# A change to a kernel

A Trainium2 kernel in raw Bass. Each change is traced through the code before it is run; then its result is given, and at the end why.

## The inputs

From the reference program:

~~~python
kernel_name = 'mk_conv_preact_d2_conv_nchw64_8ecc4f'
_drawn_inputs = setup_inputs
def setup_inputs(seed: int = 0):
    np.random.seed(seed)
    _w = jnp.asarray
    def _rec_inputs():
        import jax
        import jax.numpy as jnp
        _gk = jax.random.key(seed)
        x = -0.000125 + 0.9999 * jax.random.normal(jax.random.fold_in(_gk, 1), (8, 64, 256, 256), jnp.float32)
        return x
    x = _rec_inputs()
    def _L0_conv_setup():
        import jax, jax.numpy as jnp
        import numpy as np
        from jax import lax
        KERNEL = 3
        STRIDE = 1
        PADDING = 1
        DILATION = 1
        key = jax.random.key(seed)
        k1, k2, k3, k4, k5 = jax.random.split(key, 5)
        B, C, H, W = (8, 64, 256, 256)
        x = jax.random.normal(k1, (B, C, H, W), dtype=jnp.float32)
        depthwise_weights = jax.random.normal(k2, (C, 1, KERNEL, KERNEL), dtype=jnp.float32)
        pointwise_weights = jax.random.normal(k3, (C, C, 1, 1), dtype=jnp.float32)
        attention_weights = jax.random.normal(k4, (C, C), dtype=jnp.float32)
        global_attention_weight = jax.random.normal(k5, (C, C), dtype=jnp.float32)
        return {'x': x, 'depthwise_weights': depthwise_weights, 'pointwise_weights': pointwise_weights, 'attention_weights': attention_weights, 'global_attention_weight': global_attention_weight}
    _L0_conv_all = _L0_conv_setup()
    _L0_conv_in = {k: v for k, v in _L0_conv_all.items() if k in ('depthwise_weights', 'pointwise_weights', 'attention_weights', 'global_attention_weight', )}
    del _L0_conv_all
    def _L1_conv_setup():
        import jax, jax.numpy as jnp
        import numpy as np
        from jax import lax
        B, CIN, COUT, K, H, W = (32, 64, 64, 3, 160, 160)
        STRIDE, PAD = (1, 1)
        key = jax.random.key(seed)
        kx, kw = jax.random.split(key)
        x = jax.random.normal(kx, (B, CIN, H, W), dtype=jnp.float32)
        fan_in, fan_out = (CIN * K * K, COUT * K * K)
        std = float(np.sqrt(2.0 / (fan_in + fan_out)))
        w = jax.random.normal(kw, (COUT, CIN, K, K), dtype=jnp.float32) * std
        return {'x': x, 'w': w}
    _L1_conv_all = _L1_conv_setup()
    _L1_conv_in = {k: v for k, v in _L1_conv_all.items() if k in ('w', )}
    del _L1_conv_all
    return {
        "x": x,
        "L0_conv_depthwise_weights": _L0_conv_in["depthwise_weights"],
        "L0_conv_pointwise_weights": _L0_conv_in["pointwise_weights"],
        "L0_conv_attention_weights": _L0_conv_in["attention_weights"],
        "L0_conv_global_attention_weight": _L0_conv_in["global_attention_weight"],
        "L1_conv_w": _L1_conv_in["w"],
    }
def setup_inputs(seed=0):
    import zlib
    import numpy as np
    out = dict(_drawn_inputs(seed))
    spreads = {}
    factors = {}
    for name, (base, spread) in spreads.items():
        noise = np.random.default_rng([zlib.crc32(name.encode()), seed]).standard_normal(out[name].shape)
        drawn = base * np.exp(spread * noise) if base else spread * noise
        out[name] = jnp.asarray(drawn.astype(out[name].dtype))
    for name, factor in factors.items():
        out[name] = (out[name] * factor).astype(out[name].dtype)
    return out
~~~

## The kernel

This version passes the check below. Parts that the changes do not touch are left out, as marked.

~~~python
from contextlib import ExitStack
import concourse.bass as bass
import numpy as np
from concourse import mybir
F32 = mybir.dt.float32
F16 = mybir.dt.float16
I16 = mybir.dt.int16
I32 = mybir.dt.int32
ALU = mybir.AluOpType
ACT = mybir.ActivationFunctionType
AX = mybir.AxisListType
RMAX = bass.bass_isa.ReduceOp.max
ds = bass.ds
C = 64
G = 4
HOME = 5
RSTAT = 4
LEAD = 6
SLOTS = 16
PIECES = 16
EPS = 1e-5
PACK = 1536.0
MAGIC = 12582912.0
XSCALE = 64.0
WEXP = 2.0 ** 14
class Chunk:
    def __init__(self, v, off):
        self.i = 4 * v + off
        self.par = off % 2
        self.q = off % 4
        self.half = 2 * v + off // 2
    def at(self, *numbers):
        return isinstance(self.i, int) and self.i in numbers
def conv_preact(nc, x, att, gatt, pwT, dw, w1T, w1n, ident, same_group, members, out):
    NB, _, H, W = x.shape
    NP = H // 2
    NC = NP // G
    NH = NC // 2
    NS = NC - RSTAT
    HW = W // 2
    PW = W + 2
    HPW = HW + 2
    CE = G * W
    NPIECE = NC // PIECES if NC % PIECES == 0 else 1
    NPIECES = NC // NPIECE
# ... lines 46 to 48 left out
    x4 = x.rearrange("b c (q s) w -> b c q (s w)", s=G)
    def place(par, i):
        if isinstance(i, int) and i < HOME:
            return (par * HOME + i) * CE
        return (i + HOME) * CE
    def taken(par, ch):
        at = place(par, ch.i)
        if ch.at(0):
            return [(at, 0, G + 1)]
        if ch.at(HOME - 1):
            return [(at + W, 1, G - 1), (place(par, HOME), G, 1)]
        if ch.at(NC - 1):
            return [(at + W, 1, G - 1)]
        return [(at + W, 1, G)]
    def kept(ch):
        if ch.at(0):
            return [(SLOTS - 1, 0, 1), (0, 1, G)]
        return [(G * ch.q, 1, G - 1 if ch.at(NC - 1) else G)]
    def buf(ch, j):
        return G * ch.par + j
    HEAD = [(0, None), (1, 0), (None, 1), (None, 2), (2, 3), (None, 4), (None, 5), (3, 6), (None, 7), (4, 8),
            (None, 9), (5, 10), (None, 11), (6, 12), (7, 13), (8, 14), (9, 15)]
    LOOP = (4, 7)
    LAST = [(u - LEAD, u) for u in range(4 * LOOP[1], NC)] + [(a, None) for a in range(NC - LEAD, NC)]
    with ExitStack() as ctx:
        def sb(name, shape, dt):
            return ctx.enter_context(nc.sbuf_tensor(name, shape, dt))
        def sem(name):
            return ctx.enter_context(nc.semaphore(name))
        psA = ctx.enter_context(nc.psum_tensor("psA", [128, 2, CE], F32))
        psB = ctx.enter_context(nc.psum_tensor("psB", [128, 2, CE // 2], F32))
        psS = ctx.enter_context(nc.psum_tensor("psS", [128, 512], F32))
        ring = sb("ring", [128, (NC + HOME) * CE], F32)
        stats_x = sb("stats_x", [128, 2, CE], F32)
        xc = sb("xc", [128, 2 * G + 1, W], F32)
        xn = sb("xn", [128, 2 * G + 1, W], F16)
        xh = sb("xh", [128, SLOTS, PW], F16)
        xl = sb("xl", [128, SLOTS, PW], F16)
        sg = sb("sg", [128, 2 * G + 1, PW], F16)
# ... lines 88 to 97 left out
        dwt = sb("dwt", [128, 9], F32)
        xflat = xc[:].rearrange("p a w -> p (a w)")
        W0f = xflat[:, 0:768].rearrange("p (d k m) -> p d k m", d=3, k=4)
        W0t = xflat[:, 768:1536].rearrange("p (d k m) -> p d k m", d=3, k=4)
        rflat = rnd[:].rearrange("p a g w -> p (a g w)")
        w1m = rflat[:, 0:9 * C]
        attx, expd = (rflat[0:C, (9 + 2 * k) * C:(11 + 2 * k) * C].rearrange("p (a c) -> p a c", a=2)
                      for k in range(2))
        nflat = xn[:].rearrange("p a w -> p (a w)").bitcast(F32)
        pwt, idt, GT = (nflat[0:C, k * C:(k + 1) * C] for k in range(3))
        MT = nflat[:, 3 * C:4 * C]
        U2, soft = (nflat[0:C, k * C:(k + 2) * C].rearrange("p (a c) -> p a c", a=2) for k in (4, 6))
        w1t = pk[:].rearrange("p s w -> p (s w)")[:, 0:2 * 9 * C].bitcast(F32).rearrange("p (t c) -> p t c", t=9)
        w1s = suma[:].rearrange("p g w -> p (g w)").bitcast(F16)[:, 0:9 * C].rearrange("p (t c) -> p t c", t=9)
        magic = sb("magic", [128, 1], F32)
        wst = sb("wst", [128, 8], F32)
        aggr = sb("aggr", [128, 2], F32)
        aggr4 = sb("aggr4", [128, 2, 4], F32)
        st4 = sb("st4", [128, 3, 4], F32)
        st = sb("st", [128, 12], F32)
        early = sb("early_sqrt", [C, 1], F32)
        spare = sb("spare", [128, 1], F32)
        mean0 = sb("mean0", [128, 1], F32)
        rstd0 = sb("rstd0", [128, 1], F32)
        mean1 = sb("mean1", [128, 1], F32)
        nmean1 = sb("nmean1", [128, 1], F32)
        osc = sb("osc", [128, 1], F32)
        wmean = sb("wmean", [128, 1], F32)
        w_in = sem("w_in")
        piece_in = [sem(f"piece_in{p}") for p in range(NPIECES)]
        ld = [sem("ring_load_even"), sem("ring_load_odd")]
        lds = [sem("stats_load_even"), sem("stats_load_odd")]
        stored = [sem("store_even"), sem("store_odd")]
        chain = sem("vector_chain")
        stats_chain = sem("stats_chain")
        mean_chain = sem("mean_chain")
        pz = sem("pool_zeroed")
        exps = sem("exps")
        w1sign = sem("w1sign")
        prep_mm = sem("weight_matmuls")
        mt_rdy = sem("mt_ready")
        w0_blocks = sem("w0_blocks")
        abs_rdy = sem("abs_ready")
        amax_rdy = sem("amax_ready")
        scale_rdy = sem("scale_ready")
        w0_rdy = sem("w0_ready")
        amax_all = sem("amax_all")
        w_rdy = sem("weights_ready")
        gt_rdy = sem("gt_ready")
        u_rdy = sem("u_ready")
        bn_done = sem("bn_done")
        bnr_done = sem("bn_of_ring_done")
        xc_rdy = sem("xc_ready")
        xn_rdy = sem("xhigh_plain_ready")
        xh_rdy = sem("xhigh_ready")
        xl_rdy = sem("xlow_ready")
        a_mm = sem("a_products")
        a_post = sem("a_added")
        straight_left = sem("straight_left_bank")
        cross_left = sem("crossing_left_bank")
        sign_left = sem("crossing_left_signs")
        bank_turns = sem("bank_turns")
        sum_rdy = sem("sum_ready")
        avg_rdy = sem("avg_ready")
        mean1_rdy = sem("mean1_ready")
        sg_rdy = sem("signs_ready")
        pk_rdy = sem("packed_ready")
        b_mm = sem("b_products")
        rnd_rdy = sem("rounded_ready")
# ... lines 167 to 172 left out
        LO, HI = (0, C), (C, 128)
        block = ctx.enter_context(nc.Block())
        @block.sync
        def _(sp):
            def load_chunk(img, ch, freed=None):
                n = (img - 1) * NH + ch.half
                if not (isinstance(n, int) and n < 1):
                    sp.wait_ge(ld[ch.par], 32 * n)
                if freed is not None:
                    sp.wait_ge(stored[ch.par], 32 * freed)
                at = place(img % 2, ch.i)
                for r in range(2):
                    sp.dma_start(ring[64 * r:64 * r + 64, ds(at, CE)],
                                 xv[img, r, :, ds(ch.i * G, G), :]).then_inc(ld[ch.par], 16)
            def load_stats(img, ch):
                n = (img - 1) * NS + ch.i - RSTAT
                if not (isinstance(n, int) and n < 2):
                    sp.wait_ge(bn_done, n - 1)
                for r in range(2):
                    sp.dma_start(stats_x[64 * r:64 * r + 64, ch.par, :],
                                 x4[img, :, ds(2 * ch.i + r, 1), :]).then_inc(lds[ch.par], 16)
            def store_chunk(img, ch):
                sp.wait_ge(y_rdy, img * NC + ch.i + 1)
                n = img * NH + ch.half
                if not ch.at(0, 1):
                    sp.wait_ge(stored[ch.par], 32 * n)
                at = place(img % 2, ch.i)
                for r in range(2):
                    sp.dma_start(ov[img, r, :, ds(ch.i * G, G), :],
                                 ring[64 * r:64 * r + 64, ds(at, CE)]).then_inc(stored[ch.par], 16)
            def wait_stored(img, ch):
                sp.wait_ge(stored[ch.par], 32 * (img * NH + ch.half + 1))
            def load_piece(p):
                for r in range(2):
                    lo, hi = p * NPIECE, (p + 1) * NPIECE
                    for a, b in ((lo, min(hi, HOME)), (max(lo, HOME), hi)):
                        if a < b:
                            sp.dma_start(ring[64 * r:64 * r + 64, ds(place(0, a), (b - a) * CE)],
                                         xv[0, r, :, a * G:b * G, :]).then_inc(piece_in[p], 16)
            weights = ((attx[:, 0, :], att), (attx[:, 1, :], gatt), (pwt, pwT), (idt, ident),
                       (grp[:], same_group), (member[:], members), (dwt[0:C], dw), (dwt[C:128], dw),
                       (w1t[0:C], w1T), (w1t[C:128], w1T), (w1m[0:C, :], w1n), (w1m[C:128, :], w1n))
            for k, (dst, src) in enumerate(weights):
                sp.dma_start(dst, src).then_inc(w_in, 16)
                if k % 4 == 3:
                    load_piece(k // 4)
            for p in range(len(weights) // 4, NPIECES):
                load_piece(p)
            for i in range(HOME):
                load_chunk(1, Chunk(0, i))
            for i in range(RSTAT, 2 * RSTAT):
                load_stats(1, Chunk(0, i))
            with sp.Fori(2, NC // 4) as v:
                for q in range(4):
                    load_stats(1, Chunk(v, q))
            def turn(b, u, stats):
                if u.back2 is not None:
                    load_chunk(b + 1, u.back2, b * NH + u.back2.half + 1)
                if stats and u.ahead is not None:
                    load_stats(b + 2, u.ahead)
                if u.back1 is not None:
                    store_chunk(b, u.back1)
            class Around:
                def __init__(self, v, u):
                    static = isinstance(v, int)
                    self.back1 = Chunk(v, u - 1) if not static or u >= 1 else None
                    self.back2 = Chunk(v, u - 2) if not static or u - 2 >= HOME else None
                    self.ahead = Chunk(v, u - 6) if not static or u - 6 >= RSTAT + 2 else None
            def image(b, stats):
                if stats:
                    load_stats(b + 2, Chunk(0, RSTAT))
                    load_stats(b + 2, Chunk(0, RSTAT + 1))
                for u in range(4 * LOOP[0]):
                    turn(b, Around(0, u), stats)
                with sp.Fori(*LOOP) as v:
                    for q in range(4):
                        turn(b, Around(v, q), stats)
                for u in range(4 * LOOP[1], NC + 1):
                    turn(b, Around(0, u), stats)
                if stats:
                    load_stats(b + 2, Chunk(0, 27))
                load_chunk(b + 1, Chunk(0, NC - 1), (b + 1) * NH)
                if stats:
                    load_stats(b + 2, Chunk(0, 28))
                    load_stats(b + 2, Chunk(0, 29))
                    load_chunk(b + 2, Chunk(0, 0))
                    load_chunk(b + 2, Chunk(0, 1))
                    load_stats(b + 2, Chunk(0, 30))
                    load_stats(b + 2, Chunk(0, 31))
                    for i in range(2, HOME):
                        load_chunk(b + 2, Chunk(0, i))
            with sp.Fori(0, NB - 2) as b:
                image(b, True)
            image(NB - 2, False)
            for i in range(8):
                store_chunk(NB - 1, Chunk(0, i))
            with sp.Fori(2, NC // 4) as v:
                for q in range(4):
                    store_chunk(NB - 1, Chunk(v, q))
            wait_stored(NB - 1, Chunk(0, NC - 2))
            wait_stored(NB - 1, Chunk(0, NC - 1))
        @block.gpsimd
        def _(pool):
            for edge in (0, PW - 1):
                nc.gpsimd.memset(xh[:, :, edge:edge + 1], 0.0).then_inc(pz, 1)
                nc.gpsimd.memset(xl[:, :, edge:edge + 1], 0.0).then_inc(pz, 1)
                nc.gpsimd.memset(sg[:, :, edge:edge + 1], 0.0).then_inc(pz, 1)
            nc.gpsimd.memset(magic[:], MAGIC).then_inc(pz, 1)
            pool.wait_ge(amax_rdy, 1)
            nc.gpsimd.partition_all_reduce(wst[:, 1:2], wst[:, 0:1], 128, RMAX).then_inc(amax_all, 1)
            pool.wait_ge(w0_rdy, 2)
            nc.gpsimd.tensor_tensor(W0[:, 1], W0t, W0[:, 0], ALU.subtract).then_inc(w_rdy, 1)
            def low_part(img, ch):
                n = img * NC + ch.i
                pool.wait_ge(xn_rdy, n + 1)
                for slot, j, rows in kept(ch):
                    k = buf(ch, j)
                    ins = nc.gpsimd.tensor_tensor(xl[:, slot:slot + rows, 1:W + 1], xc[:, k:k + rows],
                                                  xn[:, k:k + rows], ALU.subtract)
                ins.then_inc(xl_rdy, 1)
            def image(img):
                for i in range(4):
                    low_part(img, Chunk(0, i))
                with pool.Fori(1, NC // 4 - 1) as v:
                    for q in range(4):
                        low_part(img, Chunk(v, q))
                for i in range(NC - 4, NC):
                    low_part(img, Chunk(0, i))
            image(0)
            with pool.Fori(0, NB - 1) as b:
                image(b + 1)
        @block.scalar
        def _(act):
            for k in range(2):
                act.wait_ge(chain, 4)
                nc.scalar.activation(expd[:, k, :], attx[:, k, :], ACT.Exp, bias=small[:, k, 1:2],
                                     accum_out=small[:, k, 2:3]).then_inc(exps, 1)
            act.wait_ge(w_in, 16 * 12)
            nc.scalar.activation(w1s, w1t, ACT.Sign).then_inc(w1sign, 1)
            act.wait_ge(exps, 2)
            nc.scalar.activation(early[:], small[:, 1, 2:3], ACT.Sqrt)
            act.wait_ge(w1sign, 1)
            for (p0, p1), rows in ((LO, (1, 0, 2)), (HI, (2, 1, 0))):
                for k, dy in enumerate(rows):
                    ins = nc.scalar.activation(W1[p0:p1, :, k, :], w1s[p0:p1, 3 * dy:3 * dy + 3, :], ACT.Copy)
            ins.then_inc(w_rdy, 1)
            act.wait_ge(mt_rdy, 1)
            for (p0, p1), rows in ((LO, (2, 1, 1, 0)), (HI, (1, 0, 2, 1))):
                for k, dy in enumerate(rows):
                    for dx in range(3):
                        ins = nc.scalar.activation(W0f[p0:p1, dx, k, :], MT[p0:p1, :], ACT.Copy,
                                                   scale=dwt[p0:p1, 3 * dy + dx:3 * dy + dx + 1])
            ins.then_inc(w0_blocks, 1)
            act.wait_ge(w0_blocks, 1)
            nc.scalar.activation(W0t, W0f, ACT.Abs).then_inc(abs_rdy, 1)
            act.wait_ge(scale_rdy, 1)
            nc.scalar.activation(W0t, W0f, ACT.Copy, scale=wst[:, 5:6]).then_inc(w0_rdy, 1)
            nc.scalar.activation(W0[:, 0], W0f, ACT.Copy, scale=wst[:, 5:6]).then_inc(w0_rdy, 1)
            act.wait_ge(pz, 7)
            def high_part(img, ch):
                n = img * NC + ch.i
                act.wait_ge(xc_rdy, n + 1)
                if not (isinstance(n, int) and n < 3):
                    act.wait_ge(a_mm, n - 2)
                k0 = buf(ch, 0 if ch.at(0) else 1)
                k1 = buf(ch, G if ch.at(NC - 1) else G + 1)
                nc.scalar.activation(xn[:, k0:k1], xc[:, k0:k1], ACT.Copy).then_inc(xn_rdy, 1)
                for (i0, i1), (o0, o1) in ((LO, HI), (HI, LO)):
                    for slot, j, rows in kept(ch):
                        k = buf(ch, j)
                        ins = nc.scalar.activation(xh[o0:o1, slot:slot + rows, 1:W + 1], xc[i0:i1, k:k + rows],
                                                   ACT.Copy)
                ins.then_inc(xh_rdy, 1)
            def signs(img, ch):
                n = img * NC + ch.i
                if ch.at(0):
                    act.wait_ge(mean1_rdy, img + 1)
                elif not ch.at(1):
                    act.wait_ge(pk_rdy, n - 1)
                for at, j, rows in taken(img % 2, ch):
                    k = buf(ch, j)
                    ins = nc.scalar.activation(sg[:, k:k + rows, 1:W + 1], ring[:, ds(at, rows * W)], ACT.Sign,
                                               bias=nmean1[:, 0:1])
                ins.then_inc(sg_rdy, 1)
            def round_b(img, ch):
                n = img * NC + ch.i
                act.wait_ge(b_mm, n + 1)
                if not ch.at(0, 1):
                    act.wait_ge(y_rdy, n - 1)
                nc.scalar.activation(rnd[:, ch.par], psB[:, ch.par], ACT.Identity, bias=magic[:, 0:1],
                                     scale=1.0 / PACK).then_inc(rnd_rdy, 1)
            def square_root(img):
                act.wait_ge(var_rdy, img + 1)
                nc.scalar.activation(st[:, 6:7], st[:, 5:6], ACT.Sqrt).then_inc(sqrt_rdy, 1)
            square_root(0)
            for i in range(4):
                high_part(0, Chunk(0, i))
            with act.Fori(1, NC // 4 - 1) as v:
                for q in range(4):
                    high_part(0, Chunk(v, q))
            for i in range(NC - 4, NC):
                high_part(0, Chunk(0, i))
            square_root(1)
            high_part(1, Chunk(0, 0))
            def steps(b, order):
                for (a, u), (a1, u1) in zip(order, order[1:]):
                    if u1 is not None and u1 > 0:
                        signs(b, Chunk(0, u1))
                    if a1 is not None and a1 > 1:
                        high_part(b + 1, Chunk(0, a1))
                    if u is not None:
                        round_b(b, Chunk(0, u))
            def image(b, stats):
                high_part(b + 1, Chunk(0, 1))
                signs(b, Chunk(0, 0))
                steps(b, HEAD + [(4 * LOOP[0] - LEAD, 4 * LOOP[0])])
                with act.Fori(*LOOP) as v:
                    for q in range(4):
                        signs(b, Chunk(v, q + 1))
                        high_part(b + 1, Chunk(v, q - LEAD + 1))
                        round_b(b, Chunk(v, q))
                steps(b, LAST)
                if stats:
                    square_root(b + 2)
                    high_part(b + 2, Chunk(0, 0))
            with act.Fori(0, NB - 2) as b:
                image(b, True)
            image(NB - 2, False)
            last = NB - 1
            signs(last, Chunk(0, 0))
            for u in range(4):
                signs(last, Chunk(0, u + 1))
                round_b(last, Chunk(0, u))
            with act.Fori(1, NC // 4 - 1) as v:
                for q in range(4):
                    signs(last, Chunk(v, q + 1))
                    round_b(last, Chunk(v, q))
            for u in range(NC - 4, NC):
                if u < NC - 1:
                    signs(last, Chunk(0, u + 1))
                round_b(last, Chunk(0, u))
        @block.tensor
        def _(pe):
# ... lines 416 to 421 left out
            def mean_average(count):
                pe.wait_ge(sum_rdy, count)
                pe.matmul(psS[:, 0:1], grp[:], st[:, 0:1], start=True, stop=True).then_inc(avg_rdy, 1)
            def gather_stats(img):
                pe.wait_ge(aggr_rdy, img + 1)
                pe.matmul(psS[:, 0:8], grp[:], aggr4[:].rearrange("p a k -> p (a k)"), start=True,
                          stop=True).then_inc(gath_rdy, 1)
            def columns(ch, first, pairs, width):
                slot = (G * ch.q + first - 1) % SLOTS
                cut = min(pairs, SLOTS - slot)
                out = [(slot, cut, 0, cut * width)]
                if cut < pairs:
                    out.append((0, pairs - cut, cut * width, pairs * width))
                return out
            def above_of(ch, g):
                if ch.at(0) and g == 0:
                    return [(SLOTS - 1, 1, W, 2 * W)]
                return columns(ch, 2 * g - 1, 2, W)
            def below_of(ch, g):
                below = columns(ch, 2 * g + 1, 2, W)
                if ch.at(NC - 1) and g == 1:
                    return [(below[0][0], 1, 0, W)]
                return below
            def piece(out0, src0, bank, weights, src, places, width, start, stop):
                for k, (slot, rows, c0, c1) in enumerate(places):
                    mm = pe.matmul(bank[out0:out0 + C, c0:c1], weights[src0:src0 + C, :],
                                   src[src0:src0 + C, slot:slot + rows, width[0]:width[0] + width[1]],
                                   start=start and k == 0, stop=stop and k + 1 == len(places))
                return mm
            def pair(cross, bank, src, dx, width, low, high, start, stop):
                piece(0, C if cross else 0, bank, low[0], src, low[1], (dx, width), start, stop)
                return piece(C, 0 if cross else C, bank, high[0], src, high[1], (dx, width), start, stop)
            def own(ch, g, part, dx, cross, start, stop=False):
                high = part < 2
                src = xh if high else xl
                at = columns(ch, 2 * g, 2, W)
                blk = 0 if high else 2
                wt = W0[:, part % 2, dx]
                return pair(cross, psA[:, ch.par, 2 * W * g:2 * W * g + 2 * W], src, dx, W,
                            (wt[:, blk, :], at), (wt[:, blk + 1, :], at), start, stop)
            def beside(ch, g, part, dx, stop=False):
                bank = psA[:, ch.par, 2 * W * g:2 * W * g + 2 * W]
                wt = W0[:, part % 2, dx]
                if part < 2:
                    return pair(False, bank, xh, dx, W, (wt[:, 3, :], above_of(ch, g)),
                                (wt[:, 2, :], below_of(ch, g)), False, stop)
                return pair(True, bank, xl, dx, W, (wt[:, 1, :], above_of(ch, g)),
                            (wt[:, 0, :], below_of(ch, g)), False, stop)
            def sign_own(ch, dx, cross, start, stop=False):
                at = columns(ch, 0, G, HW)
                return pair(cross, psB[:, ch.par], pk, dx, HW, (W1[:, dx, 0, :], at), (W1[:, dx, 1, :], at),
                            start, stop)
            def sign_beside(ch, dx):
                above = columns(ch, -1, G, HW)
                if ch.at(0):
                    above = [(SLOTS - 1, 1, HW, 2 * HW), (0, 2, 2 * HW, G * HW)]
                below = columns(ch, 1, G, HW)
                if ch.at(NC - 1):
                    below = [(below[0][0], G - 1, 0, (G - 1) * HW)]
                return pair(True, psB[:, ch.par], pk, dx, HW, (W1[:, dx, 2, :], above), (W1[:, dx, 2, :], below),
                            False, False)
            def bank_free(sem, count):
                pe.wait_ge(sem, count)
                pe.sem_inc(bank_turns, 1)
            def straight(img, a, u, k):
                n = None if a is None else img * NC + a.i
                if a is not None and k < 30:
# ... lines 489 to 491 left out
                    if j == 12 and g == 0:
                        pe.wait_ge(xl_rdy, n + 1)
                        pe.sem_inc(bank_turns, 1)
                    if j < 6:
# ... lines 496 to 510 left out
            def crossing(img, a, u, k):
                n = None if a is None else img * NC + a.i
                if a is not None and (k < 12 or 18 <= k < 30):
# ... lines 514 to 516 left out
                    if k == 6:
                        pe.wait_ge(xl_rdy, n + 1)
                        pe.sem_inc(bank_turns, 1)
                    if j < 6:
# ... lines 521 to 534 left out
            def step(img, a, u, between=None):
                if a is not None:
                    n = img * NC + a.i
                    pe.wait_ge(xh_rdy, n + 1)
                    if not (isinstance(n, int) and n < 2):
                        pe.wait_ge(a_post, n - 1)
                    pe.sem_inc(bank_turns, 1)
                for k in range(33):
# ... lines 543 to 550 left out
                    if between is not None and k == 14:
                        between()
            def steps(b, order, stats):
                for a, u in order:
                    between = None
                    if a == 0:
                        between = lambda: mean_average(b + 1)
                    if a == NC - 2 and stats:
                        between = lambda: gather_stats(b + 2)
                    step(b + 1, None if a is None else Chunk(0, a), None if u is None else Chunk(0, u), between)
# ... lines 561 to 567 left out
            for i in range(NC - 4, NC):
                step(0, Chunk(0, i), None, (lambda: gather_stats(1)) if i == NC - 2 else None)
            def image(b, stats):
                steps(b, HEAD, False)
                with pe.Fori(*LOOP) as v:
                    for q in range(4):
                        step(b + 1, Chunk(v, q - LEAD), Chunk(v, q))
                steps(b, LAST, stats)
# ... lines 576 to 587 left out
        def _(dve):
            done = [0]
            def link(ins):
                done[0] += 1
                ins.then_inc(chain, 1)
                dve.wait_ge(chain, done[0])
            def bn_tuples(src, s):
                for g in range(CE // 512):
                    ins = nc.vector.bn_stats(bnt[:, ds(2 * s + g, 1), :].rearrange("p a s -> p (a s)"),
                                             src[:, 512 * g:512 * g + 512])
                return ins
            def stats_piece(p):
                lo, hi = p * NPIECE, (p + 1) * NPIECE
                dve.wait_ge(piece_in[p], 32 * (2 if lo < HOME < hi else 1))
                for i in range(lo, hi):
                    at = place(0, i)
                    ins = bn_tuples(ring[:, at:at + CE], i)
                return ins
# ... lines 606 to 613 left out
            for k in range(2):
                link(nc.vector.reciprocal(small[:, k, 3:4], small[:, k, 2:3]))
                ins = nc.vector.tensor_scalar(soft[:, k, :], expd[:, k, :], small[:, k, 3:4], None, ALU.mult)
            ins.then_inc(gt_rdy, 1)
            stats_piece(3)
            dve.wait_ge(prep_mm, 1)
# ... lines 620 to 634 left out
            dve.wait_ge(amax_all, 1)
            link(nc.vector.tensor_scalar(wst[:, 2:3], wst[:, 1:2], 1e-30, None, ALU.max))
            link(nc.vector.tensor_scalar(wst[:, 3:4].bitcast(I32), wst[:, 2:3].bitcast(I32), 0x7F800000, None,
                                         ALU.bitwise_and))
            link(nc.vector.reciprocal(wst[:, 4:5], wst[:, 3:4]))
            nc.vector.tensor_scalar(wst[:, 5:6], wst[:, 4:5], WEXP, None, ALU.mult).then_inc(scale_rdy, 1)
            nc.vector.tensor_scalar(osc[:], wst[:, 3:4], 1.0 / (WEXP * XSCALE), None, ALU.mult)
            for p in range(8, NPIECES):
                ins = stats_piece(p)
            class Steps:
                def __init__(self, sem, each, img, k=0):
                    self.sem, self.count = sem, img * each + k
                def link(self, ins):
                    self.count = self.count + 1
                    ins.then_inc(self.sem, 1)
                    dve.wait_ge(self.sem, self.count)
            STATS_STEPS = 14
            def landed(img, ch):
                dve.wait_ge(ld[ch.par], 32 * ((img - 1) * NH + ch.half + 1))
            def stats_chunk(img, ch):
                if ch.at(*range(RSTAT)):
                    landed(img, ch)
                    at = place(img % 2, ch.i)
                    bn_tuples(ring[:, ds(at, CE)], ch.i).then_inc(bnr_done, 1)
                    return
                dve.wait_ge(lds[ch.par], 32 * ((img - 1) * (NS // 2) + ch.half - RSTAT // 2 + 1))
                bn_tuples(stats_x[:, ch.par, :], ch.i).then_inc(bn_done, 1)
            def stats_parts(img):
                steps = Steps(stats_chain, STATS_STEPS, img)
                if not (isinstance(img, int) and img == 0):
                    dve.wait_ge(bn_done, img * NS)
                    dve.wait_ge(bnr_done, img * RSTAT)
                nc.vector.memset(spare[:], 0.0)
                steps.link(nc.vector.bn_aggr(aggr[:], bnt[:].rearrange("p n s -> p (n s)")))
                nc.vector.tensor_scalar(aggr4[:, 0, :], member[:], aggr[:, 0:1], None, ALU.mult)
                nc.vector.tensor_scalar(aggr4[:, 1, :], member[:], aggr[:, 1:2], None,
                                        ALU.mult).then_inc(aggr_rdy, 1)
            def stats_of_group(img):
                dve.wait_ge(gath_rdy, img + 1)
                steps = Steps(stats_chain, STATS_STEPS, img, 1)
                steps.link(nc.vector.reduce_sum(st[:, 1:2], psS[:, 0:4], AX.X))
                steps.link(nc.vector.tensor_scalar(st[:, 2:3], st[:, 1:2], 0.25, None, ALU.mult))
                steps.link(nc.vector.tensor_scalar(st4[:, 0, :], psS[:, 0:4], st[:, 2:3], None, ALU.subtract))
                steps.link(nc.vector.tensor_tensor(st4[:, 1, :], st4[:, 0, :], st4[:, 0, :], ALU.mult))
                steps.link(nc.vector.tensor_tensor(st4[:, 2, :], st4[:, 1, :], psS[:, 4:8], ALU.add))
                steps.link(nc.vector.reduce_sum(st[:, 3:4], st4[:, 2, :], AX.X))
                nc.vector.tensor_scalar(st[:, 5:6], st[:, 3:4], 0.25, EPS, ALU.mult, ALU.add).then_inc(var_rdy, 1)
                if not (isinstance(img, int) and img == 0):
                    dve.wait_ge(xc_rdy, img * NC)
                steps.link(nc.vector.tensor_copy(mean0[:], st[:, 2:3]))
                dve.wait_ge(sqrt_rdy, img + 1)
                steps.link(nc.vector.reciprocal(st[:, 7:8], st[:, 6:7]))
                steps.link(nc.vector.tensor_tensor(st[:, 8:9], st[:, 5:6], st[:, 7:8], ALU.mult))
                steps.link(nc.vector.tensor_tensor(st[:, 9:10], st[:, 8:9], st[:, 7:8], ALU.mult))
                steps.link(nc.vector.tensor_scalar(st[:, 10:11], st[:, 9:10], -0.5, 1.5, ALU.mult, ALU.add))
                steps.link(nc.vector.tensor_tensor(st[:, 11:12], st[:, 10:11], st[:, 7:8], ALU.mult))
                steps.link(nc.vector.tensor_scalar(rstd0[:], st[:, 11:12], XSCALE, None, ALU.mult))
            def sum_of_x1(img):
                dve.wait_ge(a_post, (img + 1) * NC)
                nc.vector.reduce_sum(st[:, 0:1], acc[:], AX.X).then_inc(sum_rdy, 1)
            def mean_of_x1(img):
                dve.wait_ge(avg_rdy, img + 1)
                steps = Steps(mean_chain, 1, img)
                steps.link(nc.vector.tensor_scalar(mean1[:], psS[:, 0:1], 1.0 / (4 * NP * W), None, ALU.mult))
                nc.vector.tensor_scalar(nmean1[:], mean1[:], -1.0, None, ALU.mult).then_inc(mean1_rdy, 1)
            def normalise(img, ch):
                n = img * NC + ch.i
                if not (isinstance(img, int) and img == 0):
                    landed(img, ch)
                    if not ch.at(NC - 1):
                        landed(img, ch.next)
                if not (isinstance(n, int) and n < 2):
                    dve.wait_ge(xh_rdy, n - 1)
                    dve.wait_ge(xl_rdy, n - 1)
                for at, j, rows in taken(img % 2, ch):
                    k = buf(ch, j)
                    ins = nc.vector.tensor_scalar(xc[:, k:k + rows], ring[:, ds(at, rows * W)], mean0[:, 0:1],
                                                  rstd0[:, 0:1], ALU.subtract, ALU.mult)
                ins.then_inc(xc_rdy, 1)
            def add_layer0(img, ch):
                dve.wait_ge(a_mm, img * NC + ch.i + 1)
                here = ring[:, ds(place(img % 2, ch.i), CE)]
                nc.vector.scalar_tensor_tensor(out=here, in0=psA[:, ch.par, :], scalar=osc[:, 0:1], in1=here,
                                               op0=ALU.mult, op1=ALU.add,
                                               accum_out=acc[:, ds(ch.i, 1)]).then_inc(a_post, 1)
            def pack(img, ch):
                n = img * NC + ch.i
                if not ch.at(0, 1, 2):
                    dve.wait_ge(b_mm, n - 2)
                dve.wait_ge(sg_rdy, n + 1)
                for slot, j, rows in kept(ch):
                    k = buf(ch, j)
                    ins = nc.vector.scalar_tensor_tensor(out=pk[:, slot:slot + rows], in0=sg[:, k:k + rows, HW:PW],
                                                         scalar=PACK, in1=sg[:, k:k + rows, 0:HPW], op0=ALU.mult,
                                                         op1=ALU.add)
                ins.then_inc(pk_rdy, 1)
            def add_layer1(img, ch):
                n = img * NC + ch.i
                here = ring[:, ds(place(img % 2, ch.i), CE)].rearrange("p (s w) -> p s w", s=G)
                if not ch.at(0):
                    dve.wait_ge(y_rdy, n)
                dve.wait_ge(rnd_rdy, n + 1)
                sumb = rnd[:, ch.par].bitcast(I16)[:, :, 0:2 * HW:2]
                nc.vector.scalar_tensor_tensor(out=suma[:], in0=sumb, scalar=-PACK,
                                               in1=psB[:, ch.par, 0:G * HW].rearrange("p (s w) -> p s w", s=G),
                                               op0=ALU.mult, op1=ALU.add).then_inc(suma_rdy, 1)
                nc.vector.scalar_tensor_tensor(out=here[:, :, HW:W], in0=sumb, scalar=wmean[:, 0:1],
                                               in1=here[:, :, HW:W], op0=ALU.mult, op1=ALU.add)
                dve.wait_ge(suma_rdy, n + 1)
                nc.vector.scalar_tensor_tensor(out=here[:, :, 0:HW], in0=suma[:], scalar=wmean[:, 0:1],
                                               in1=here[:, :, 0:HW], op0=ALU.mult,
                                               op1=ALU.add).then_inc(y_rdy, 1)
            def chunk(i, v=0):
                ch = Chunk(v, i)
                ch.next = Chunk(v, i + 1)
                return ch
            link(ins)
            stats_parts(0)
            stats_of_group(0)
            dve.wait_ge(w_rdy, 2)
            def first(i, v, ring_chunk=None):
                if not (isinstance(v, int) and i == 0):
                    add_layer0(0, chunk(i - 1, v))
                if not (isinstance(v, int) and i == NC - 1):
                    normalise(0, chunk(i + 1, v))
                if ring_chunk is not None:
                    stats_chunk(1, chunk(ring_chunk))
                if not isinstance(v, int) or 1 <= i <= NC - 4:
                    stats_chunk(1, chunk(i + 3, v))
# ... lines 764 to 775 left out
            normalise(1, chunk(0))
            def step(b, a0, a1, u1, u0, taken_stats):
                if a0 is not None:
                    add_layer0(b + 1, a0)
                if a1 is not None:
                    normalise(b + 1, a1)
                if u0 is not None:
                    add_layer1(b, u0)
                if u1 is not None:
                    pack(b, u1)
                for k in taken_stats:
                    stats_chunk(b + 2, k)
            def statics(b, order, of):
                for (a0, u0), (a, u), (a1, u1) in zip(order, order[1:], order[2:]):
                    step(b, *(None if i is None else chunk(i) for i in (a0, a1, u1, u0)),
                         [chunk(k) for k in of.get((a, u), ())])
                    if a == NC - 3 and of:
                        stats_parts(b + 2)
                    if a == NC - 2 and of:
                        stats_of_group(b + 2)
            STATS = {(u - LEAD, u): (u - 7,) for u in range(12, NC)}
            STATS |= {(26, None): (25, 26), (27, None): (27, 28), (28, None): (29, 30, 0), (29, None): (31, 1, 2, 3)}
            def image(b, stats):
                of = STATS if stats else {}
                add_layer0(b, chunk(NC - 1))
                sum_of_x1(b)
                normalise(b + 1, chunk(1))
                mean_of_x1(b)
                if stats:
                    stats_chunk(b + 2, chunk(RSTAT))
                pack(b, chunk(0))
                u = 4 * LOOP[0]
                statics(b, HEAD + [(u - LEAD, u)], of)
                with dve.Fori(*LOOP) as v:
                    for q in range(4):
                        step(b, chunk(q - LEAD - 1, v), chunk(q - LEAD + 1, v), chunk(q + 1, v), chunk(q - 1, v),
                             [chunk(q - 7, v)] if stats else [])
                u = 4 * LOOP[1]
                statics(b, [(u - LEAD - 1, u - 1)] + LAST + [(None, None)], of)
                if stats:
                    normalise(b + 2, chunk(0))
# ... lines 817 to 835 left out
def kernel(x, L0_conv_depthwise_weights, L0_conv_pointwise_weights, L0_conv_attention_weights,
# ... lines 837 to 855 left out
    args = [nc.dram_tensor(k, v.shape, F32, kind="ExternalInput").ap() for k, v in arrays.items()]
    out = nc.dram_tensor("out_y", arrays["in_x"].shape, F32, kind="ExternalOutput").ap()
# ... lines 858 to 861 left out
~~~

## The check

Each version is built for the chip and then run in the instruction-level simulator with its race detector on. The run must end, and the outputs must be finite and agree with the reference within bounds. A version can fail by a data race, a semaphore race, a deadlock, NaN or inf, wrong values, a read of memory that it has not written, or a refusal by the build. The simulator fills memory that was never written with NaN and refuses most reads of bytes that still belong to an earlier tile. The race detector takes semaphore waits and drains, with what follows from them, as order. Queue order serves between TensorE's matmuls and transposes, except in the row-tile case below; on another engine it does not order a compute instruction's write after an earlier compute instruction's read, whatever the distance. It also counts as data races, when nothing orders them, two engines on one PSUM bank and 32-partition quadrant, reads included; two matmuls from different row tiles of one tiling mode into one bank and quadrant; and two Pool instructions in which different Q7 cores both read or both write the same 16 partitions, the cores being counted from each operand's start partition. A wait on an engine's compute instruction covers its earlier compute instructions. Most reads of SBUF or PSUM bytes last written under another tensor's name are refused, padding included.

## Change 1, to the kernel above

~~~diff
--- before.py
+++ after.py
@@ -121,6 +121,7 @@
         rstd0 = sb("rstd0", [128, 1], F32)
         mean1 = sb("mean1", [128, 1], F32)
         nmean1 = sb("nmean1", [128, 1], F32)
+        shift0 = sb("shift0", [128, 1], F32)
         osc = sb("osc", [128, 1], F32)
         wmean = sb("wmean", [128, 1], F32)
         w_in = sem("w_in")
@@ -148,6 +149,7 @@
         bn_done = sem("bn_done")
         bnr_done = sem("bn_of_ring_done")
         xc_rdy = sem("xc_ready")
+        norm_rdy = sem("norm_ready")
         xn_rdy = sem("xhigh_plain_ready")
         xh_rdy = sem("xhigh_ready")
         xl_rdy = sem("xlow_ready")
@@ -226,15 +228,18 @@
                 for q in range(4):
                     load_stats(1, Chunk(v, q))
             def turn(b, u, stats):
-                if u.back2 is not None:
+                if u.back2 is not None and u.early:
                     load_chunk(b + 1, u.back2, b * NH + u.back2.half + 1)
+                if u.back1 is not None:
+                    store_chunk(b, u.back1)
                 if stats and u.ahead is not None:
                     load_stats(b + 2, u.ahead)
-                if u.back1 is not None:
-                    store_chunk(b, u.back1)
+                if u.back2 is not None and not u.early:
+                    load_chunk(b + 1, u.back2, b * NH + u.back2.half + 1)
             class Around:
                 def __init__(self, v, u):
                     static = isinstance(v, int)
+                    self.early = static and u < 2 * LEAD
                     self.back1 = Chunk(v, u - 1) if not static or u >= 1 else None
                     self.back2 = Chunk(v, u - 2) if not static or u - 2 >= HOME else None
                     self.ahead = Chunk(v, u - 6) if not static or u - 6 >= RSTAT + 2 else None
@@ -285,6 +290,7 @@
             def low_part(img, ch):
                 n = img * NC + ch.i
                 pool.wait_ge(xn_rdy, n + 1)
+                pool.wait_ge(xc_rdy, n + 1)
                 for slot, j, rows in kept(ch):
                     k = buf(ch, j)
                     ins = nc.gpsimd.tensor_tensor(xl[:, slot:slot + rows, 1:W + 1], xc[:, k:k + rows],
@@ -329,20 +335,39 @@
             nc.scalar.activation(W0t, W0f, ACT.Copy, scale=wst[:, 5:6]).then_inc(w0_rdy, 1)
             nc.scalar.activation(W0[:, 0], W0f, ACT.Copy, scale=wst[:, 5:6]).then_inc(w0_rdy, 1)
             act.wait_ge(pz, 7)
+            def landed(img, ch):
+                act.wait_ge(ld[ch.par], 32 * ((img - 1) * NH + ch.half + 1))
             def high_part(img, ch):
                 n = img * NC + ch.i
-                act.wait_ge(xc_rdy, n + 1)
+                if ch.at(0):
+                    act.wait_ge(norm_rdy, img + 1)
+                if not (isinstance(img, int) and img == 0):
+                    landed(img, ch)
+                    if not ch.at(NC - 1):
+                        landed(img, ch.next)
+                if not (isinstance(n, int) and n < 2):
+                    act.wait_ge(xl_rdy, n - 1)
                 if not (isinstance(n, int) and n < 3):
                     act.wait_ge(a_mm, n - 2)
-                k0 = buf(ch, 0 if ch.at(0) else 1)
-                k1 = buf(ch, G if ch.at(NC - 1) else G + 1)
-                nc.scalar.activation(xn[:, k0:k1], xc[:, k0:k1], ACT.Copy).then_inc(xn_rdy, 1)
+                for at, j, rows in taken(img % 2, ch):
+                    k = buf(ch, j)
+                    ins = nc.scalar.activation(xn[:, k:k + rows], ring[:, ds(at, rows * W)], ACT.Identity,
+                                               bias=shift0[:, 0:1], scale=rstd0[:, 0:1])
+                ins.then_inc(xn_rdy, 1)
                 for (i0, i1), (o0, o1) in ((LO, HI), (HI, LO)):
-                    for slot, j, rows in kept(ch):
-                        k = buf(ch, j)
-                        ins = nc.scalar.activation(xh[o0:o1, slot:slot + rows, 1:W + 1], xc[i0:i1, k:k + rows],
-                                                   ACT.Copy)
+                    for at, j, rows in taken(img % 2, ch):
+                        for slot, j0, rows0 in kept(ch):
+                            r0, r1 = max(j, j0), min(j + rows, j0 + rows0)
+                            if r0 < r1:
+                                ins = nc.scalar.activation(xh[o0:o1, slot + r0 - j0:slot + r1 - j0, 1:W + 1],
+                                                           ring[i0:i1, ds(at + (r0 - j) * W, (r1 - r0) * W)],
+                                                           ACT.Identity, bias=shift0[i0:i1, 0:1],
+                                                           scale=rstd0[i0:i1, 0:1])
                 ins.then_inc(xh_rdy, 1)
+            def chunk(i, v=0):
+                ch = Chunk(v, i)
+                ch.next = Chunk(v, i + 1)
+                return ch
             def signs(img, ch):
                 n = img * NC + ch.i
                 if ch.at(0):
@@ -365,36 +390,36 @@
                 act.wait_ge(var_rdy, img + 1)
                 nc.scalar.activation(st[:, 6:7], st[:, 5:6], ACT.Sqrt).then_inc(sqrt_rdy, 1)
             square_root(0)
-            for i in range(4):
-                high_part(0, Chunk(0, i))
-            with act.Fori(1, NC // 4 - 1) as v:
+            for i in range(8):
+                high_part(0, chunk(i))
+            with act.Fori(2, NC // 4 - 1) as v:
                 for q in range(4):
-                    high_part(0, Chunk(v, q))
+                    high_part(0, chunk(q, v))
             for i in range(NC - 4, NC):
-                high_part(0, Chunk(0, i))
+                high_part(0, chunk(i))
             square_root(1)
-            high_part(1, Chunk(0, 0))
+            high_part(1, chunk(0))
             def steps(b, order):
                 for (a, u), (a1, u1) in zip(order, order[1:]):
                     if u1 is not None and u1 > 0:
                         signs(b, Chunk(0, u1))
                     if a1 is not None and a1 > 1:
-                        high_part(b + 1, Chunk(0, a1))
+                        high_part(b + 1, chunk(a1))
                     if u is not None:
                         round_b(b, Chunk(0, u))
             def image(b, stats):
-                high_part(b + 1, Chunk(0, 1))
+                high_part(b + 1, chunk(1))
                 signs(b, Chunk(0, 0))
                 steps(b, HEAD + [(4 * LOOP[0] - LEAD, 4 * LOOP[0])])
                 with act.Fori(*LOOP) as v:
                     for q in range(4):
                         signs(b, Chunk(v, q + 1))
-                        high_part(b + 1, Chunk(v, q - LEAD + 1))
+                        high_part(b + 1, chunk(q - LEAD + 1, v))
                         round_b(b, Chunk(v, q))
                 steps(b, LAST)
                 if stats:
                     square_root(b + 2)
-                    high_part(b + 2, Chunk(0, 0))
+                    high_part(b + 2, chunk(0))
             with act.Fori(0, NB - 2) as b:
                 image(b, True)
             image(NB - 2, False)
@@ -681,6 +706,7 @@
                 nc.vector.tensor_scalar(st[:, 5:6], st[:, 3:4], 0.25, EPS, ALU.mult, ALU.add).then_inc(var_rdy, 1)
                 if not (isinstance(img, int) and img == 0):
                     dve.wait_ge(xc_rdy, img * NC)
+                    dve.wait_ge(xh_rdy, img * NC)
                 steps.link(nc.vector.tensor_copy(mean0[:], st[:, 2:3]))
                 dve.wait_ge(sqrt_rdy, img + 1)
                 steps.link(nc.vector.reciprocal(st[:, 7:8], st[:, 6:7]))
@@ -689,6 +715,8 @@
                 steps.link(nc.vector.tensor_scalar(st[:, 10:11], st[:, 9:10], -0.5, 1.5, ALU.mult, ALU.add))
                 steps.link(nc.vector.tensor_tensor(st[:, 11:12], st[:, 10:11], st[:, 7:8], ALU.mult))
                 steps.link(nc.vector.tensor_scalar(rstd0[:], st[:, 11:12], XSCALE, None, ALU.mult))
+                nc.vector.tensor_scalar(shift0[:], mean0[:], rstd0[:, 0:1], -1.0, ALU.mult,
+                                        ALU.mult).then_inc(norm_rdy, 1)
             def sum_of_x1(img):
                 dve.wait_ge(a_post, (img + 1) * NC)
                 nc.vector.reduce_sum(st[:, 0:1], acc[:], AX.X).then_inc(sum_rdy, 1)
@@ -704,7 +732,6 @@
                     if not ch.at(NC - 1):
                         landed(img, ch.next)
                 if not (isinstance(n, int) and n < 2):
-                    dve.wait_ge(xh_rdy, n - 1)
                     dve.wait_ge(xl_rdy, n - 1)
                 for at, j, rows in taken(img % 2, ch):
                     k = buf(ch, j)
~~~

### Trace

1. The diff, in order.
 - New tile `shift0` [128,1] F32 and new semaphore `norm_rdy`.
 - `turn`: for `early` (static u < 12) the order becomes load, store, stats; otherwise store, stats, load. Touches `ld`, `stored`, `lds`, `bn_done`, `y_rdy`.
 - `low_part` adds a wait on `xc_rdy`.
 - `high_part` reads `ring` instead of `xc`, with `shift0` and `rstd0`. It waits on `norm_rdy`, `ld` and `xl_rdy`, and no longer on `xc_rdy`.
 - The ScalarE loops use `chunk` with `next`; image 0 has eight static chunks, then `Fori(2, ...)`.
 - `stats_of_group` waits on `xh_rdy` and writes `shift0`. `normalise` drops its `xh_rdy` wait.

2. Sizes: NP = 128, NC = 32, NH = 16, NS = 28, CE = 1024. The visible large tiles (`ring` 151552, `stats_x` 8192, `xc` 9216, `xn` 4608, `xh` and `xl` 16512, `sg` 4644 bytes) make 194724 bytes. The other declarations are partly left out, so no total can be formed. The growth is one [128,1] tile.

3. Indices of `high_part`.
 - Chunk 0: `taken` gives rows 0..4; `kept` gives (15,0,1) and (0,1,4). The overlaps are row 0 to slot 15, and rows 1..4 to slots 0..3 from `at + W`.
 - Chunk 4: `taken` gives j 1..3, then j 4 from `place(par, 5)`; slots 0..2, then 3.
 - Chunk 31: three rows to slots 12..14.
 - A loop chunk: `at + W`, four rows, running into row 0 of the next chunk, which is contiguous for i ≥ 5.

 Does a symbolic chunk ever need the HOME split? The image-0 loop starts at v = 2, chunk 8, and the later loop at 4*4-5 = 11. Chunk 4 is always static. For offset -5, `half` is 2v-3, the half of 4v-5. The indices agree.

4. Operands. ScalarE takes scale and bias as per-partition [128,1] operands. The 2-D ring slice against a 3-D output is the shape pairing that `signs` has. Input and output halves cross as in the old copies, and `shift0[i0:i1]` follows the input half. `shift0` is a legal VectorE op: fp32 pointer scalar, then an immediate. `xn` and `xh` come from the same formula on the same elements, so they round alike. `xl = xc - xn` absorbs the small difference between (x-mean)*rstd and x*rstd+shift. Values stay close.

5. Who writes `shift0` and `rstd0` before the first read? `steps.link` on `rstd0` waits for it, then `shift0` increments `norm_rdy`. `high_part(img, 0)` waits for img+1, and later chunks follow on the same queue. Can the next image overwrite them under a ScalarE read? `dve.wait_ge(xh_rdy, img * NC)` precedes `mean0`, `rstd0` and `shift0`; with img = 2 it needs 64, so all of image 1's `high_part` has finished. VectorE's own reads of `mean0` precede instructions covered by `xc_rdy`. Ordered.

6. Does `high_part` read landed ring data? For image 0, `norm_rdy` 1 follows `stats_parts(0)`, which follows the bn_stats of every piece, each behind its `piece_in`. For image 1, chunk 0, the waits are 32 on even and 32 on odd, covering chunks 0 and 1. Each parity's next load waits for the previous one's full 32n, so no later increment can satisfy an earlier count.

7. Does `add_layer0` overwrite the ring under ScalarE? It writes chunk i after `a_mm` i+1. The PE step for i waits `xh_rdy` i+1, covering `high_part(i)` and the earlier read of row 0 of i by `high_part(i-1)`. `high_part(i+1)` starts at row 1 of i+1, so it is disjoint. VectorE's own `normalise(i)` read against that write goes through `xc_rdy`, the new Pool wait, `xl_rdy` and the PE's `wait_ge(xl_rdy, n + 1)`; the surrounding PE lines are partly left out. Ring reloads wait on `stored`, which follows all this.

8. Buffer reuse. `xn` and `xc` alternate on rows 1..4 and 5..8. Chunk n overwrites chunk n-2's rows: both writers wait `xl_rdy` n-1, and Pool is now the only reader of each. At n = 32, 31 covers chunk 30. `xh` still waits `a_mm` n-2: chunk n replaces n-4's slots, last read by chunk n-3. Pool's `xl` write inherits that through `xn_rdy`.

9. Aliases. `xn` holds `MT`, `GT`, `soft` and others. `MT` is read by ScalarE before `w0_blocks`, which that engine waits on. PE's reads of the others precede `prep_mm` and the later results VectorE consumes before `norm_rdy`; some of those lines are left out. `xc` still holds `W0t`, and only `normalise` writes it, behind `w_rdy` 2. `pz` 7 still precedes `xh` writes. The dropped `xc_rdy` leaves no alias open in the printed lines.

10. SP order, early. `normalise(b+1,4)` needs chunk 5 and sits before `add_layer1(6)`. Turn 7 must therefore load 5 before storing 6: u = 7 is early, so it does. `normalise(5)` sits before `add_layer1(8)` and needs load 6 from turn 8, which waits only for store 6.

 At u = 12 the order flips: store 11, stats 6, load 10. Load 10 serves `normalise(9)`, which sits before `add_layer1(13)`. y of 11 does not need it.

11. SP order, middle and end. At turn u, store u-1 needs VectorE centre u, where `normalise(u-5)` needs chunk u-4, loaded in turn u-2. Stats u-6 needs bn of u-8, done at centre u-1 and loaded in turn u-2. Turn 32 stores 31, whose addition precedes stats 25 and 26 at centre (26, None); only then is stats 26 loaded. Chunk 30 follows, then stats 27 and chunk 31, for the later centres. `stored` waits count the opposite parity from the store just issued, so the counts hold.

12. Does the new `xh_rdy` wait close a cycle? At a = 30 VectorE has done `add_layer0(29)` and `normalise(31)`. `high_part(31)` needs `a_mm` through 28, `xl` through 29 and chunk 31 landed, all already reached. `square_root` comes after it on ScalarE, and `var_rdy` is raised before the wait. `high_part(b+2,0)` then waits for `norm_rdy`, which needs only that root. No cycle. Elsewhere ScalarE's new waits were implied by the former `xc_rdy` wait.

13. Weighing: the riskiest new access is ScalarE's ring read beside `add_layer0`'s in-place write, closed by `pe.wait_ge(xh_rdy, n + 1)` ahead of `a_mm`. The new statistics overwrite is closed by `dve.wait_ge(xh_rdy, img * NC)`, and the SP reorder by the `early` split. No failure is found, so the forecast is a pass, with small risk in unseen lines and in space.

Verdict before the run: it passes the check (chance of passing: 88 in 100).

### Result

The version passed the check. It also gave the right result on a Trainium2 chip.

## Why change 1 passed

A near version deadlocked:

~~~text
DeadlockException: Deadlock detected!
simulate(): machine quiescent with 5 timeline(s) still parked — deadlock:
  Core 0: DVE waits for SP, SP waits for DVE.
  The program has branches, so an instruction said to be still to come may never run.
  Core 0: DVE is stuck at I-14076 (EventSemaphore, just before kernel.py:735): ring_load_odd (Sem118) is 64 and must be >= 96. SP I-449 (DMACopy, kernel.py:187) would add 16, but comes 7 instructions after I-15850, where SP is stuck; 43 more instructions would add to it.
[cut]
~~~

From that version to this one:

~~~diff
--- before.py
+++ after.py
@@ -229,13 +229,16 @@
                     load_stats(1, Chunk(v, q))
             def turn(b, u, stats):
+                if u.back2 is not None and u.early:
+                    load_chunk(b + 1, u.back2, b * NH + u.back2.half + 1)
                 if u.back1 is not None:
                     store_chunk(b, u.back1)
                 if stats and u.ahead is not None:
                     load_stats(b + 2, u.ahead)
-                if u.back2 is not None:
+                if u.back2 is not None and not u.early:
                     load_chunk(b + 1, u.back2, b * NH + u.back2.half + 1)
             class Around:
                 def __init__(self, v, u):
                     static = isinstance(v, int)
+                    self.early = static and u < 2 * LEAD
                     self.back1 = Chunk(v, u - 1) if not static or u >= 1 else None
                     self.back2 = Chunk(v, u - 2) if not static or u - 2 >= HOME else None
~~~

In the order store, stats, load, the most fragile place is SP's turn 7. The near version always issued the load last.

With b = 0, `landed(1, chunk 5)` requires 32 × (2 + 1) = 96 on the odd load semaphore. Chunks 1 and 3 have given 64, exactly the value in the message.

`normalise(1, 4)` makes this wait at centre (None, 7), before `add_layer1(b, u0)` with u0 = 6. In the near version SP first executes `store_chunk(0, 6)`, whose `sp.wait_ge(y_rdy, img * NC + ch.i + 1)` needs 7. Only `add_layer1(0, 6)` can supply the seventh. VectorE waits for the load and SP for the addition. The message names both engines and the semaphore; that SP stands at this `y_rdy` wait is likely, since its wait is cut.

Here `self.early = static and u < 2 * LEAD` is true at u = 7, so chunk 5 loads first. That load needs 96 on the odd `stored` (stores 1, 3, 5), and store 5 was issued in turn 6.

From u = 12 each row of HEAD advances both a and u, so `normalise(u - 5)` at centre u needs chunk u - 4, loaded in turn u - 2. The deciding rule, that SP waits in program order, comes from the code and the message.

The trace in hindsight. Step 10 decided it: it derived that turn 7 must load 5 before storing 6, which is the cycle the near version ran into.

False details:
- Step 10, "waits only for store 6": `load_chunk` also waits `ld`, 96 on even for chunk 6, met by earlier loads.
- Step 7, "Ring reloads wait on `stored`": `load_chunk(b + 2, Chunk(0, 0))` to chunk 4 pass no `freed`. Earlier `stored` waits on the same SP queue cover them.
- Step 9, "only `normalise` writes it": ScalarE also writes `xc` bytes as `W0f` and `W0t`.
- Step 11, "the opposite parity from the store just issued": `load_chunk(b + 1, Chunk(0, NC - 1), (b + 1) * NH)` waits on the odd `stored`, the parity of store 31, which turn 32 has just issued. The count still holds, because it includes that store.

Steps 2, 7 and 9 rested partly on left-out lines. The pass settles the open space and alias doubts for the checker; the chip run gave the right result.

To carry over. When loads and stores on one queue are reordered, check at the start of the schedule, where the lead is shorter, whether a store's wait needs a result whose producer first waits for the load placed behind it.
